# A change to a kernel

A Trainium2 kernel in Tile for eight cores. Each change is traced through the code before it is run; then its result is given, and at the end why.

## The inputs

From the reference program:

~~~python
kernel_name = 'mk_adaln_ffn_d1_seqx_r8_fa4d2c'
_drawn_inputs = setup_float32
def setup_float32(seed: int=0):
    np.random.seed(seed)
    _w = jnp.asarray
    def _rec_inputs():
        import jax
        import jax.numpy as jnp
        _rk = jax.random.key(0)
        x = -0.000125 + 0.9999 * jax.random.normal(jax.random.fold_in(_rk, 1), (128, 32, 512), jnp.float32)
        _lenS = 32 - jax.random.randint(jax.random.fold_in(_rk, 7), (128,), 0, max(1, 32 // 4) + 1, jnp.int32)
        _lenS2 = 32 - jax.random.randint(jax.random.fold_in(_rk, 8), (128,), 0, max(1, 32 // 4) + 1, jnp.int32)
        cond_128 = 0.0061147 + 1.02565 * jax.random.normal(jax.random.fold_in(_rk, 11), (128, 128), jnp.float32)
        fside_S_0 = -0.022604 + 0.987366 * jax.random.normal(jax.random.fold_in(_rk, 12), (32,), jnp.float32)
        return (x, cond_128, fside_S_0)
    x, cond_128, fside_S_0 = _rec_inputs()
    def _L0_cond_setup():
        import jax, jax.numpy as jnp
        import numpy as np
        from jax import lax
        N, C_IN, L = (32, 32, 512)
        C_OUT, K, GROUPS = (32, 9, 4)
        C_DIM, PAD, STRIDE = (128, 4, 1)
        key = jax.random.key(0)
        k1, k2, k3, k4, k5 = jax.random.split(key, 5)
        x = jax.random.normal(k1, (N, C_IN, L), dtype=jnp.float32)
        c = jax.random.normal(k2, (N, C_DIM), dtype=jnp.float32)
        weight = jax.random.normal(k3, (C_OUT, C_IN // GROUPS, K), dtype=jnp.float32)
        c_weight = jax.random.normal(k4, (C_OUT, C_DIM), dtype=jnp.float32)
        bias = jax.random.normal(k5, (C_OUT,), dtype=jnp.float32)
        return {'x': x, 'c': c, 'weight': weight, 'c_weight': c_weight, 'bias': bias}
    _L0_cond_all = _L0_cond_setup()
    _L0_cond_in = {k: v for k, v in _L0_cond_all.items() if k in ('weight', 'c_weight')}
    del _L0_cond_all
    def _L0_ffn_setup():
        import jax, jax.numpy as jnp
        import numpy as np
        D = 512
        F = 1376
        B, S = (4, 256)
        key = jax.random.key(0)
        k_x, k_g, k_u, k_d = jax.random.split(key, 4)
        scale = 0.02
        return {'x': jax.random.normal(k_x, (B, S, D), dtype=jnp.float32), 'W_gate': jax.random.normal(k_g, (F, D), dtype=jnp.float32) * scale, 'W_up': jax.random.normal(k_u, (F, D), dtype=jnp.float32) * scale, 'W_down': jax.random.normal(k_d, (D, F), dtype=jnp.float32) * scale}
    _L0_ffn_all = _L0_ffn_setup()
    _L0_ffn_in = {k: v for k, v in _L0_ffn_all.items() if k in ('W_gate', 'W_up', 'W_down')}
    del _L0_ffn_all
    return {'x': x, 'cond_128': cond_128, 'fside_S_0': fside_S_0, 'L0_cond_weight': _L0_cond_in['weight'], 'L0_cond_c_weight': _L0_cond_in['c_weight'], 'L0_ffn_W_gate': _L0_ffn_in['W_gate'], 'L0_ffn_W_up': _L0_ffn_in['W_up'], 'L0_ffn_W_down': _L0_ffn_in['W_down']}
def setup_float32(seed=0):
    import zlib
    import numpy as np
    out = dict(_drawn_inputs(seed))
    spreads = {}
    factors = {}
    for name, (base, spread) in spreads.items():
        noise = np.random.default_rng([zlib.crc32(name.encode()), seed]).standard_normal(out[name].shape)
        drawn = base * np.exp(spread * noise) if base else spread * noise
        out[name] = jnp.asarray(drawn.astype(out[name].dtype))
    for name, factor in factors.items():
        out[name] = (out[name] * factor).astype(out[name].dtype)
    return out
def setup_inputs():
    return {k: jnp.asarray(v).astype(jnp.bfloat16) for k, v in setup_float32(0).items()}
~~~

## The kernel

This version passes the check below.

~~~python
from concourse import mybir
import concourse.bass as bass
from concourse.libnrt import PhysicalAddress, get_dma_mask_from_physical, logical_to_physical_core_id
BF = mybir.dt.bfloat16
F32 = mybir.dt.float32
ALU = mybir.AluOpType
ACTF = mybir.ActivationFunctionType
ENG = mybir.EngineType
NT = 11
TA = 384
def input_shard_spec():
    ax = ("core_a", "core_b", "hbm")
    return {"x": (ax, None, None), "cond_128": (ax, None), "L0_ffn_W_down": (ax, None)}
def kernel(tc, ins, outs):
    nc = tc.nc
    x, cond, bias = ins["x"], ins["cond_128"], ins["fside_S_0"]
    cw, ctxw = ins["L0_cond_weight"], ins["L0_cond_c_weight"]
    wg, wu, wd = ins["L0_ffn_W_gate"], ins["L0_ffn_W_up"], ins["L0_ffn_W_down"]
    ov = outs[0][:, :, :].rearrange("(r t n) c l -> t (n c) r l", r=8, t=4)
    with (
        tc.sbuf_pool(name="sb", bufs=1) as sb,
        tc.sbuf_pool(name="wk", bufs=3) as wk,
        tc.psum_pool(name="ps", bufs=2) as ps,
    ):
        mask = sb.tile([32, 4], BF, name="mask")
        ident = sb.tile([128, 128], BF, name="ident")
        cwn = sb.tile([32, 8, 9], BF, name="cwn")
        condn = sb.tile([16, 128], BF, name="condn")
        ctxn = sb.tile([32, 128], BF, name="ctxn")
        brow = sb.tile([1, 32], BF, name="brow")
        e1 = sb.tile([32, 9, 4, 8], BF, name="e1")
        e2 = sb.tile([32, 15, 32], BF, name="e2")
        wp = sb.tile([128, 5, 2, 2, 32], BF, name="wp")
        wp4 = sb.tile([128, 3, 4, 32], BF, name="wp4")
        ones = sb.tile([1, 128], BF, name="ones")
        sgd = sb.tile([1, 128], BF, name="sgd")
        tps = sb.tile([128, 48], BF, name="tps")
        sv = sb.tile([128, 512], F32, name="sv")
        ht = sb.tile([128, 4, 512], BF, name="ht")
        zero = sb.tile([128, 512], BF, name="zero")
        xr = [sb.tile([128, 4 if c in (1, 2) else 2, 520], BF, name=f"xr{c}") for c in range(4)]
        nat = {k: sb.tile([128, 512], BF, name=f"nat{k}") for k in "gu"}
        own = {m: sb.tile([128, 512], BF, name=f"own{m}") for m in "gu"}
        allw = {m: sb.tile([128, 8, 512], BF, name=f"all{m}") for m in "gu"}
        late = {(m, t): sb.tile([128, 4, 128], BF, name=f"late{m}{t}") for t in (8, 9, 10) for m in "gu"}
        latet = {(m, t): sb.tile([128, 4, 4, 32], BF, name=f"latet{m}{t}") for t in (8, 9, 10) for m in "gu"}
        wdn = sb.tile([128, 2, 352], BF, name="wdn")
        wdm = sb.tile([128, 704], BF, name="wdm")
        wdt = sb.tile([128, 8, 704], BF, name="wdt")
        xn = sb.tile([128, 4, 512], BF, name="xn")
        sg = [sb.tile([128, TA], BF, name=f"sg{t}") for t in range(NT)]
        acta = [sb.tile([128, TA], BF, name=f"acta{t}") for t in range(NT)]
        actb = sb.tile([128, NT, 512 - TA], BF, name="actb")
        ys = [sb.tile([128, 256], BF, name=f"ys{k}") for k in range(8)]
        lands = [sb.tile([128, 8, 256], BF, name=f"land{k}") for k in range(8)]
        shared = [l[:] for l in lands] + [allw["g"][:], allw["u"][:], wdt[:]]
        with tc.collective(replica_groups=[list(range(8))], shared_outs=shared, sems=11) as cc:
            with tc.manual_schedule():
                for c in range(4):
                    nc.vector.memset(xr[c][:, :, 0:4], 0.0)
                    nc.vector.memset(xr[c][:, :, 512:520], 0.0)
                nc.vector.memset(mask[:], 1.0)
                nc.vector.memset(ident[:], 1.0)
                nc.vector.memset(zero[:], 0.0)
                nc.vector.memset(e2[:, 0:3], 0.0)
                nc.vector.memset(e2[:, 12:15], 0.0)
                nc.vector.memset(wp[:], 0.0)
                nc.vector.memset(ones[:], 1.0)
                for m in "gu":
                    nc.vector.memset(late[m, 10][:], 0.0)
                for base, cm, st in ((0, 1, -8), (7, -1, 8)):
                    nc.gpsimd.affine_select(
                        out=mask[:], in_=mask[:], compare_op=ALU.is_ge, fill=0.0,
                        base=base, pattern=[[st, 4]], channel_multiplier=cm,
                    )
                def load_x(c):
                    xc = x[4 * c : 4 * c + 4]
                    if c in (1, 2):
                        nc.sync.dma_start(out=xr[c][0:32, :, 4:516], in_=xc.rearrange("n c l -> c n l"))
                    else:
                        xc = xc.rearrange("(pr n) c l -> (n c) pr l", n=2)
                        nc.sync.dma_start(out=xr[c][0:64, :, 4:516], in_=xc)
                        if c == 3:
                            nc.sync.dma_start(out=xr[c][64:128, :, 3:515], in_=xc)
                def shift(c):
                    if c == 0:
                        nc.vector.tensor_copy(xr[c][64:128, :, 0:519], xr[c][0:64, :, 1:520])
                    else:
                        nc.vector.tensor_copy(xr[c][32:64, :, 0:519], xr[c][0:32, :, 1:520])
                        nc.vector.tensor_copy(xr[c][64:128, :, 0:518], xr[c][0:64, :, 2:520])
                rows = {m: w[:, :].rearrange("(a f) d -> a f d", a=4) for m, w in (("g", wg), ("u", wu))}
                quad = {m: w[:, :].rearrange("(a f) d -> f a d", a=4) for m, w in (("g", wg), ("u", wu))}
                nc.sync.dma_start(out=cwn[:], in_=cw[:, :, :])
                pid = nc.scalar.partition_id()
                load_x(0)
                nc.gpsimd.dma_start(out=ctxn[:], in_=ctxw[:, :])
                nc.gpsimd.dma_start(out=condn[:], in_=cond[:, :])
                nc.gpsimd.dma_start(out=brow[:], in_=bias[:].rearrange("(o c) -> o c", o=1))
                nc.gpsimd.memset(wdn[:, :, 344:352], 0.0)
                nc.gpsimd.affine_select(
                    out=ident[:], in_=ident[:], compare_op=ALU.is_equal, fill=0.0,
                    base=0, pattern=[[-1, 128]], channel_multiplier=1,
                )
                own_rows = {m: rows[m][:, bass.ds(pid * 32, 32), :] for m in "gu"}
                nc.scalar.dma_start(out=nat["g"][:], in_=own_rows["g"])
                for c in (1, 2, 3):
                    load_x(c)
                nc.scalar.dma_start(out=nat["u"][:], in_=own_rows["u"])
                nc.scalar.activation(sgd[:], ones[:], ACTF.Silu)
                for db in range(2):
                    nc.sync.dma_start(
                        out=wdn[:, db, 0:344],
                        in_=wd[32 * db : 32 * db + 32, :].rearrange("j (a f) -> a j f", a=4),
                    )
                for t in (8, 9, 10):
                    nj = 32 if t < 10 else 24
                    for m in "gu":
                        for q in range(4):
                            nc.sync.dma_start(
                                out=late[m, t][32 * q : 32 * q + nj],
                                in_=quad[m][32 * t : 32 * t + nj, :, 128 * q : 128 * q + 128],
                            )
                nc.sync.dma_start(out=xn[:], in_=x[:, :, :].rearrange("(t n) c l -> (n c) t l", t=4))
                warm = ps.tile([128, 512], F32, name="warm", tag="pg")
                for _ in range(6):
                    nc.tensor.matmul(warm[:], zero[:, 0:128], zero[:], start=True, stop=True)
                nc.vector.tensor_tensor(
                    e1[:],
                    cwn[:].rearrange("c i k -> c k i").unsqueeze(2).broadcast_to([32, 9, 4, 8]),
                    mask[:].unsqueeze(1).unsqueeze(3).broadcast_to([32, 9, 4, 8]),
                    ALU.mult,
                )
                nc.vector.transpose(
                    e2[:, 3:12].rearrange("p k c -> p (k c)"), e1[:].rearrange("p k g i -> p (k g i)")
                )
                shift(0)
                for j in range(2):
                    src = e2[:, j + 2 : j + 12, :].rearrange("c (p r) o -> c p r o", r=2)
                    for n in range(2):
                        q = 2 * j + n
                        nc.vector.tensor_copy(wp[32 * q : 32 * q + 32, :, :, n, :], src)
                for j in range(4):
                    nc.gpsimd.tensor_copy(
                        wp4[32 * j : 32 * j + 32].rearrange("p b s c -> p (b s) c"), e2[:, j : j + 12, :]
                    )
                def conv(c, prs=(0, 1), hp=None):
                    if hp is None:
                        hp = ps.tile([128, 4, 128], F32, name="hp", tag=("h", "h", "pg", "pu")[c])
                    if c in (0, 3):
                        for pr in prs:
                            for h in range(2):
                                for p in range(5):
                                    base = 2 * h + 2 * p
                                    nc.tensor.matmul(
                                        hp[:, 2 - 2 * h : 4 - 2 * h, 64 * pr : 64 * pr + 64],
                                        xr[c][:, pr, base : base + 509 : 4],
                                        wp[:, p].rearrange("p r n c -> p (r n c)"),
                                        start=(p == 0),
                                        stop=(p == 4),
                                    )
                    else:
                        for n in range(4):
                            for p in range(3):
                                nc.tensor.matmul(
                                    hp[:, :, 32 * n : 32 * n + 32],
                                    xr[c][:, n, 4 * p : 4 * p + 509 : 4],
                                    wp4[:, p].rearrange("p s c -> p (s c)"),
                                    start=(p == 0),
                                    stop=(p == 2),
                                )
                    return hp
                def evac(c, hp):
                    nc.vector.tensor_tensor(
                        ht[:, :, 128 * c : 128 * c + 128],
                        hp[:],
                        sv[:, 128 * c : 128 * c + 128].unsqueeze(1).broadcast_to([128, 4, 128]),
                        ALU.add,
                    )
                def petrans(src, tag):
                    pt = ps.tile([128, 512], BF, name="pt", tag=tag)
                    for b in range(4):
                        nc.tensor.transpose(pt[:, 128 * b : 128 * b + 128], src[:, b:512:4], ident[:])
                    return pt
                ptg = petrans(nat["g"], "pu")
                nc.vector.tensor_copy(own["g"][:], ptg[:])
                tp = ps.tile([128, 48], BF, name="tp", tag="y")
                nc.tensor.transpose(tp[:, 0:32], ctxn[:], ident[0:32, 0:32])
                nc.tensor.transpose(tp[:, 32:48], condn[:], ident[0:16, 0:16])
                nc.scalar.copy(tps[:], tp[:])
                shift(1)
                shift(2)
                hp0 = conv(0)
                sp = ps.tile([128, 16, 32], F32, name="sp", tag="y")
                nc.tensor.matmul(
                    sp[:], ones[:], brow[:].unsqueeze(1).broadcast_to([1, 16, 32]), start=True, stop=False
                )
                for n in range(16):
                    nc.tensor.matmul(
                        sp[:, n, :],
                        tps[:, 32 + n : 33 + n].broadcast_to([128, 128]),
                        tps[:, 0:32],
                        start=False,
                        stop=(n == 15),
                    )
                nc.scalar.copy(sv[:], sp[:].rearrange("p n c -> p (n c)"))
                ptu = petrans(nat["u"], "pu")
                nc.scalar.copy(own["u"][:], ptu[:])
                hp1 = conv(1)
                hp3 = conv(3, [0])
                hp2 = conv(2)
                conv(3, [1], hp3)
                evac(0, hp0)
                evac(1, hp1)
                evac(2, hp2)
                evac(3, hp3)
                def late_trans(m, t):
                    nc.vector.transpose(latet[m, t][:], late[m, t][:].rearrange("p a (i b) -> p b a i", b=4))
                for m, t in (("g", 8), ("u", 8), ("g", 9), ("u", 9)):
                    late_trans(m, t)
                nc.vector.transpose(
                    wdm[:].rearrange("p (t b j) -> p t b j", b=2, j=32),
                    wdn[:].rearrange("p b (t i) -> p t b i", i=32),
                )
                pat = "R p f -> S p R f"
                cc.remote_dma_broadcast_einops(allw["g"][:], own["g"][:], remote_sem=cc.sems[8], repeat=pat)
                cc.remote_dma_broadcast_einops(allw["u"][:], own["u"][:], remote_sem=cc.sems[9], repeat=pat)
                cc.wait_inc(cc.sems[8], 16, acquire=[allw["g"][:]])
                cc.wait_inc(cc.sems[9], 16, acquire=[allw["u"][:]])
                cc.remote_dma_broadcast_einops(wdt[:], wdm[:], remote_sem=cc.sems[10], repeat=pat)
                cc.wait_inc(cc.sems[10], 16, acquire=[wdt[:]])
                def lhs(m, t, b):
                    if t < 8:
                        return allw[m][:, t, 128 * b : 128 * b + 128]
                    return latet[m, t][:, b].rearrange("p a i -> p (a i)")
                def proj(m, t, out, lo, hi):
                    for b in range(4):
                        nc.tensor.matmul(out, lhs(m, t, b), ht[:, 3 - b, lo:hi], start=(b == 0), stop=(b == 3))
                def gate_a(t):
                    pt = ps.tile([128, TA], F32, name="pg", tag="pg")
                    proj("g", t, pt[:], 0, TA)
                    nc.scalar.activation(sg[t][:], pt[:], ACTF.Silu)
                def up_a(t):
                    pt = ps.tile([128, TA], F32, name="pu", tag=("pu", "pg")[t % 2 if t < 8 else 0])
                    proj("u", t, pt[:], 0, TA)
                    nc.vector.tensor_tensor(acta[t][:], sg[t][:], pt[:], ALU.mult)
                for t in range(8):
                    gate_a(t)
                for t in range(8):
                    up_a(t)
                    if t == 3:
                        late_trans("g", 10)
                    if t == 5:
                        late_trans("u", 10)
                for t in (8, 9, 10):
                    gate_a(t)
                    up_a(t)
                def down(k):
                    i, dh = k // 2, k % 2
                    py = ps.tile([128, 256], F32, name="py", tag="y")
                    for t in range(NT):
                        a = acta[t][:, 128 * i : 128 * i + 128] if i < 3 else actb[:, t, :]
                        nc.tensor.matmul(
                            py[:],
                            a,
                            wdt[:, 4 * dh : 4 * dh + 4, 64 * t : 64 * t + 64],
                            start=(t == 0),
                            stop=(t == NT - 1),
                        )
                    nc.vector.tensor_tensor(ys[k][:], py[:], xn[:, i, 256 * dh : 256 * dh + 256], ALU.add)
                for k in range(6):
                    down(k)
                for ts in (range(0, 4), range(4, 8), range(8, NT)):
                    n = len(ts)
                    pb = {}
                    for m in "gu":
                        pt = ps.tile([128, 4, 128], F32, name=f"p{m}", tag=f"p{m}")
                        for e, t in enumerate(ts):
                            proj(m, t, pt[:, e, :], TA, 512)
                        pb[m] = pt
                    sb_ = wk.tile([128, 4, 128], BF, name="sgb")
                    nc.scalar.activation(sb_[:, 0:n], pb["g"][:, 0:n], ACTF.Silu)
                    nc.vector.tensor_tensor(actb[:, ts[0] : ts[0] + n], sb_[:, 0:n], pb["u"][:, 0:n], ALU.mult)
                for k in range(6, 8):
                    down(k)
            for arm in tc.SwitchCoreId([ENG.Pool, ENG.SP], n=128):
                rank = arm.logical % 8
                base = arm.logical - rank
                if rank == 0:
                    cc.wait_entry_barrier(synchronizes=[lands[0][:]])
                    for k in range(8):
                        i, dh = k // 2, k % 2
                        nc.sync.dma_start(out=ov[i][:, 0, 256 * dh : 256 * dh + 256], in_=ys[k][:])
                        tot = sum(
                            bin(
                                get_dma_mask_from_physical(
                                    logical_to_physical_core_id(base + r, arm.node_id_4, trn_type="TRN2"),
                                    logical_to_physical_core_id(base, arm.node_id_4, trn_type="TRN2"),
                                )
                            ).count("1")
                            for r in range(1, 8)
                        )
                        cc.wait_inc(cc.sems[k], tot, acquire=[lands[k][:]])
                        nc.sync.dma_start(
                            out=ov[i][:, 1:8, 256 * dh : 256 * dh + 256], in_=lands[k][:, 1:8, :]
                        )
                else:
                    pd = logical_to_physical_core_id(base, arm.node_id_4, trn_type="TRN2")
                    pa = PhysicalAddress.from_phys(pd, node_id=arm.node_id_4)
                    mask = get_dma_mask_from_physical(arm.pa.phys, pd)
                    for k in range(8):
                        cc.remote_dma(
                            lands[k][:, rank, :],
                            ys[k][:],
                            remote_sem=cc.sems[k],
                            pid=pa.pnc,
                            routing_id=pa.rid,
                            dma_engine_mask=mask,
                        )
~~~

## The check

Each version is built for the chip and then run in the instruction-level simulator with its race detector on. The run must end, and the outputs must be finite and agree with the reference within bounds. A version can fail by a data race, a semaphore race, a deadlock, NaN or inf, wrong values, a read of memory that it has not written, or a refusal by the build. The simulator fills memory that was never written with NaN and refuses most reads of bytes that still belong to an earlier tile. Tile gives a tile its slot at its first write; tiles of one tag take their slots in the order in which the code first writes them, while other ready work may be reordered; a deadlock over slots is found when the kernel is built.

## Change 1, to the kernel above

~~~diff
--- before.py
+++ after.py
@@ -27,7 +27,7 @@
         cwn = sb.tile([32, 8, 9], BF, name="cwn")
         condn = sb.tile([16, 128], BF, name="condn")
         ctxn = sb.tile([32, 128], BF, name="ctxn")
-        brow = sb.tile([1, 32], BF, name="brow")
+        brow = sb.tile([128, 32], BF, name="brow")
         e1 = sb.tile([32, 9, 4, 8], BF, name="e1")
         e2 = sb.tile([32, 15, 32], BF, name="e2")
         wp = sb.tile([128, 5, 2, 2, 32], BF, name="wp")
@@ -38,7 +38,7 @@
         sv = sb.tile([128, 512], F32, name="sv")
         ht = sb.tile([128, 4, 512], BF, name="ht")
         zero = sb.tile([128, 512], BF, name="zero")
-        xr = [sb.tile([128, 4 if c in (1, 2) else 2, 520], BF, name=f"xr{c}") for c in range(4)]
+        xr = [sb.tile([128, 4 if c else 2, 520], BF, name=f"xr{c}") for c in range(4)]
         nat = {k: sb.tile([128, 512], BF, name=f"nat{k}") for k in "gu"}
         own = {m: sb.tile([128, 512], BF, name=f"own{m}") for m in "gu"}
         allw = {m: sb.tile([128, 8, 512], BF, name=f"all{m}") for m in "gu"}
@@ -56,16 +56,19 @@
         shared = [l[:] for l in lands] + [allw["g"][:], allw["u"][:], wdt[:]]
         with tc.collective(replica_groups=[list(range(8))], shared_outs=shared, sems=11) as cc:
             with tc.manual_schedule():
-                for c in range(4):
+                def pads(c):
                     nc.vector.memset(xr[c][:, :, 0:4], 0.0)
                     nc.vector.memset(xr[c][:, :, 512:520], 0.0)
+                pads(0)
                 nc.vector.memset(mask[:], 1.0)
                 nc.vector.memset(ident[:], 1.0)
                 nc.vector.memset(zero[:], 0.0)
+                nc.vector.memset(ones[:], 1.0)
+                for c in (1, 2, 3):
+                    pads(c)
                 nc.vector.memset(e2[:, 0:3], 0.0)
                 nc.vector.memset(e2[:, 12:15], 0.0)
                 nc.vector.memset(wp[:], 0.0)
-                nc.vector.memset(ones[:], 1.0)
                 for m in "gu":
                     nc.vector.memset(late[m, 10][:], 0.0)
                 for base, cm, st in ((0, 1, -8), (7, -1, 8)):
@@ -75,16 +78,19 @@
                     )
                 def load_x(c):
                     xc = x[4 * c : 4 * c + 4]
-                    if c in (1, 2):
+                    if c:
                         nc.sync.dma_start(out=xr[c][0:32, :, 4:516], in_=xc.rearrange("n c l -> c n l"))
+                        if c == 3:
+                            nc.sync.dma_start(out=xr[c][32:64, :, 3:515], in_=xc.rearrange("n c l -> c n l"))
                     else:
-                        xc = xc.rearrange("(pr n) c l -> (n c) pr l", n=2)
-                        nc.sync.dma_start(out=xr[c][0:64, :, 4:516], in_=xc)
-                        if c == 3:
-                            nc.sync.dma_start(out=xr[c][64:128, :, 3:515], in_=xc)
+                        nc.sync.dma_start(
+                            out=xr[c][0:64, :, 4:516], in_=xc.rearrange("(pr n) c l -> (n c) pr l", n=2)
+                        )
                 def shift(c):
                     if c == 0:
                         nc.vector.tensor_copy(xr[c][64:128, :, 0:519], xr[c][0:64, :, 1:520])
+                    elif c == 3:
+                        nc.scalar.copy(xr[c][64:128, :, 0:518], xr[c][0:64, :, 2:520])
                     else:
                         nc.vector.tensor_copy(xr[c][32:64, :, 0:519], xr[c][0:32, :, 1:520])
                         nc.vector.tensor_copy(xr[c][64:128, :, 0:518], xr[c][0:64, :, 2:520])
@@ -95,7 +101,7 @@
                 load_x(0)
                 nc.gpsimd.dma_start(out=ctxn[:], in_=ctxw[:, :])
                 nc.gpsimd.dma_start(out=condn[:], in_=cond[:, :])
-                nc.gpsimd.dma_start(out=brow[:], in_=bias[:].rearrange("(o c) -> o c", o=1))
+                nc.gpsimd.dma_start(out=brow[:], in_=bias[:].unsqueeze(0).broadcast_to([128, 32]))
                 nc.gpsimd.memset(wdn[:, :, 344:352], 0.0)
                 nc.gpsimd.affine_select(
                     out=ident[:], in_=ident[:], compare_op=ALU.is_equal, fill=0.0,
@@ -122,7 +128,7 @@
                             )
                 nc.sync.dma_start(out=xn[:], in_=x[:, :, :].rearrange("(t n) c l -> (n c) t l", t=4))
                 warm = ps.tile([128, 512], F32, name="warm", tag="pg")
-                for _ in range(6):
+                for _ in range(5):
                     nc.tensor.matmul(warm[:], zero[:, 0:128], zero[:], start=True, stop=True)
                 nc.vector.tensor_tensor(
                     e1[:],
@@ -146,7 +152,7 @@
                 def conv(c, prs=(0, 1), hp=None):
                     if hp is None:
                         hp = ps.tile([128, 4, 128], F32, name="hp", tag=("h", "h", "pg", "pu")[c])
-                    if c in (0, 3):
+                    if c == 0:
                         for pr in prs:
                             for h in range(2):
                                 for p in range(5):
@@ -182,33 +188,36 @@
                         nc.tensor.transpose(pt[:, 128 * b : 128 * b + 128], src[:, b:512:4], ident[:])
                     return pt
                 ptg = petrans(nat["g"], "pu")
-                nc.vector.tensor_copy(own["g"][:], ptg[:])
+                nc.scalar.copy(own["g"][:], ptg[:])
+                shift(1)
+                shift(2)
+                hp0 = conv(0, [0])
                 tp = ps.tile([128, 48], BF, name="tp", tag="y")
                 nc.tensor.transpose(tp[:, 0:32], ctxn[:], ident[0:32, 0:32])
                 nc.tensor.transpose(tp[:, 32:48], condn[:], ident[0:16, 0:16])
                 nc.scalar.copy(tps[:], tp[:])
-                shift(1)
-                shift(2)
-                hp0 = conv(0)
+                conv(0, [1], hp0)
                 sp = ps.tile([128, 16, 32], F32, name="sp", tag="y")
-                nc.tensor.matmul(
-                    sp[:], ones[:], brow[:].unsqueeze(1).broadcast_to([1, 16, 32]), start=True, stop=False
-                )
                 for n in range(16):
                     nc.tensor.matmul(
                         sp[:, n, :],
                         tps[:, 32 + n : 33 + n].broadcast_to([128, 128]),
                         tps[:, 0:32],
-                        start=False,
-                        stop=(n == 15),
-                    )
-                nc.scalar.copy(sv[:], sp[:].rearrange("p n c -> p (n c)"))
+                        start=True,
+                        stop=True,
+                    )
+                nc.gpsimd.tensor_tensor(
+                    sv[:].rearrange("p (n c) -> p n c", c=32),
+                    sp[:],
+                    brow[:].unsqueeze(1).broadcast_to([128, 16, 32]),
+                    ALU.add,
+                )
                 ptu = petrans(nat["u"], "pu")
+                shift(3)
                 nc.scalar.copy(own["u"][:], ptu[:])
                 hp1 = conv(1)
-                hp3 = conv(3, [0])
                 hp2 = conv(2)
-                conv(3, [1], hp3)
+                hp3 = conv(3)
                 evac(0, hp0)
                 evac(1, hp1)
                 evac(2, hp2)
~~~

### Trace

1. The hunks in order.
- `brow` grows from `[1, 32]` to `[128, 32]` BF.
- `xr[3]` grows from 2 to 4 in its middle dimension, so all of `xr[1..3]` are `[128, 4, 520]`.
- The pad memsets move into `pads(c)`; `ones` is memset earlier.
- `load_x(3)` now loads partitions 0:32 at columns 4:516 and 32:64 at columns 3:515. `load_x(0)` keeps its form.
- `shift(3)` is new: a ScalarE copy from 0:64 to 64:128.
- The `brow` load is a broadcast DMA on the gpsimd queue.
- Warm matmuls go from 6 to 5, on tag `pg`.
- `conv` uses the paired path only for c == 0; c == 3 takes the `wp4` path.
- `own["g"]` is evacuated by ScalarE, shifts 1 and 2 move up, `conv(0)` is split around `tp`, and the bias matmul into `sp` goes.
- `sp` is evacuated into `sv` by `nc.gpsimd.tensor_tensor`.
- `shift(3)` follows `ptu`; `conv(3)` runs whole, after `conv(2)`.

2. Space. `brow` adds nothing to the bytes per partition if the allocator reserves a row on all 128 partitions. `xr[3]` adds 2*520*2 = 2080 bytes per partition. An estimate of the rest:
- `lands`: 8 * 8*256*2 = 32768; `ys`: 8*512 = 4096.
- `allw`: 2*8192 = 16384; `wdt`: 8*704*2 = 11264; `late` and `latet`: 12*1024 = 12288.
- `sg` and `acta`: 22*768 = 16896; `actb`: 11*128*2 = 2816; `ht` and `xn`: 8192; `xr`: 2080+3*4160 = 14560.
- The rest is below 20 KiB.

The sum is near 135 KiB against about 208 KiB. Space closes.

3. Pads. `pads(3)` zeroes columns 0:4 and 512:520 on all 128 partitions and four images. The load to 0:32 writes 4:516, overlapping the pad in 512:516; the memset comes first in code, so Tile's write-after-write dependency orders the DMA behind it. The load to 32:64 writes 3:515, overlapping column 3 and columns 512:515, and is ordered likewise. For row j=0 the sample l sits at column l+4, for row j=1 at l+3. Column 515 in 32:64 stays zero, which is correct, since it stands for l=512.

4. `shift(3)` reads 0:64 columns 2:520 and writes 64:128 columns 0:518. Partitions 64:96 then hold a shift by 2 and 96:128 a shift by 3 (1 from the load, 2 from the copy). Columns 518:520 of 64:128 keep zero from `pads`. The width is 518 on both sides, with source `[64,4,518]` equal to destination `[64,4,518]`. The ranges are disjoint in partitions, and the source is written before the read. ScalarE may read and write SBUF with a start at partition 64 or 0. This has the same content as the vector version for c = 1, 2.

5. `conv(3)` on `wp4`: for n in 0..3, p in 0..2, `xr[3][:, n, 4p:4p+509:4]`. At p=2 the slice is 8:517:4, whose last index is 516. Column 516 is within 520. For s, `wp4[32j]` holds `e2[:, j:j+12]`; tap index k+3 = j+4b+s. Output order s matches `evac`'s `ht[:, s, 128c...]`, as with c = 1, 2. Paired output columns were 64*pr + 32*n + channel, which equals 32 times the image index; the new 32*n is the same layout. Values agree.

6. Tag order. `hp` tags: c=0 and c=1 on `h`, c=2 on `pg`, c=3 on `pu`. Before: ptg (`pu`), tp (`y`), hp0 (`h`), sp (`y`), ptu (`pu`), hp1, hp3 (`pu`), hp2 (`pg`). After, the first writes are ptg, hp0, tp, sp, ptu, hp1, hp2, hp3. On `pu`: ptg, ptu, hp3, two slots; hp3 needs ptg released, which follows the ScalarE copy into `own["g"]`. No cycle arises. The eight banks are four tags times two, unchanged.

7. ScalarE order. The queue runs the nat loads, Silu, the copy of `own["g"]`, the copy of `tps`, then `shift(3)` and the copy of `own["u"]`. `own["g"]` waits on `ptg`, which waits on `nat["g"]` and `ident`; neither needs a later ScalarE op. `shift(3)` waits on the sync DMAs only. Does `ptu`'s release stand behind `shift(3)` with a loop? `shift(3)` does not depend on PE, so no.

8. Split of `conv(0)`: hp0 columns 0:64 of each row first, then 64:128. Do start flags of the second half spoil the first? `start=True` clears bits, not data, and the first half's groups are finished (stop at p=4). The transposes between them write the `y` bank, not hp0's. The new starts in conv 3 by n behave as in c = 1. These close.

9. `sp` without the bias matmul. Each n now has `start=True, stop=True` on columns 32n:32n+32; each is a single matmul, overwriting its own 32 columns and clearing bits only. All 512 columns are written by n=0..15. The data are sound up to that point.

10. Evacuation of `sp`. The new line is `nc.gpsimd.tensor_tensor(sv..., sp[:], brow[:]..., ALU.add)`. `sp` comes from `ps.tile([128, 16, 32], F32, name="sp", tag="y")`, with `ps = tc.psum_pool(...)`. So a GpSimd instruction has an input operand in PSUM. Is that legal? The Trainium skill, on PSUM, says GpSimd has neither read nor write ports to PSUM, and that any GpSimd op with a PSUM operand fails the back end's verifier ("GPSIMD Instructions cannot access PSUM"). Does anything reroute it? The engine is named explicitly as `nc.gpsimd`, not `nc.any`, so Tile's choice of engine does not apply. The line is not conditional; it is traced once in every build. It therefore meets a refusal before any data are simulated.

11. Remaining places. The `brow` broadcast load has a step of 0 on the DRAM source, which a source may have; the destination names each element once. `brow` is written before its read at the add. `ones` is still needed by `sgd`'s Silu and is written before it. The warm tile at 5 trips still writes all of its bank on each trip. The semaphores and the tail of remote DMAs are untouched. The shapes of the add agree: `sv` viewed as `[128,16,32]`, `sp` the same, `brow` broadcast to it.

12. Weighing. Loads, shifts, convolution layout, slots and start flags all hold. The one fault is the GpSimd read of `sp` in PSUM, certain on every schedule and met at build. The forecast is a refusal by the build on that operand.

Verdict before the run: the build refuses it (chance of passing: 3 in 100).

### Result

The version was refused by the build.

~~~text
ValueError: I-320 (InstTensorTensor): ins[0], tensor 'sp_303', is in PSUM, which the Pool engine (nc.gpsimd) cannot read or write, and the compiler refuses it. Issue this instruction on nc.vector or nc.scalar, or give it a tensor in SBUF
~~~

## Trying a fix

Step 10 found this fault. The message's `ins[0]`, tensor `sp_303`, is `sp`, taken from `tc.psum_pool`, and I-320 is the add issued on `nc.gpsimd`. The repair supplies an engine that reads PSUM and adds two tensors: `nc.vector`. No other printed Pool instruction names PSUM.

~~~diff
--- before.py
+++ after.py
@@ -207,5 +207,5 @@
                         stop=True,
                     )
-                nc.gpsimd.tensor_tensor(
+                nc.vector.tensor_tensor(
                     sv[:].rearrange("p (n c) -> p n c", c=32),
                     sp[:],
~~~

VectorE may take one input from PSUM, and `brow` and `sv` lie in SBUF, so the refusal goes. The add now stands on the vector queue between `shift(2)` and `evac(0, hp0)`; it waits for `sp`, whose producers need no later vector instruction, so no loop arises. Space and slots are unchanged. The small remaining risk is a second fault in `shift(3)` or the new `conv(3)` layout, which the refusal hid; both agree with images 1 and 2. Chance of passing: 93 in 100.

The patched version passed the check.

The run confirms that VectorE may do this add; the patched version was not run on a chip. The patch cures the fault and adds no order beyond the add's own place on the vector queue. It gives up only the placing of the add on Pool. The forecast's "both agree with images 1 and 2" is false: `c` counts groups of four images, so the match is with groups 1 and 2.

## Why change 1 failed

The deciding rule is that the Pool engine can neither read nor write PSUM; the build's message and the Trainium skill's PSUM page both give it. It depends on no schedule or data. Before the change, `nc.scalar.copy(sv[:], sp[:].rearrange("p n c -> p (n c)"))` protected the evacuation: ScalarE may read PSUM, and the bias was already summed into the bank by a matmul.

On a chip. The build refuses this version, so no program exists and nothing reaches a chip.

The trace in hindsight. The forecast was right, and step 10 decided it.

Step 7 is false where it says "`shift(3)` waits on the sync DMAs only". The copy also reads columns 516:520 of partitions 0:64 and overwrites 64:128, which VectorE's `pads(3)` memsets write, so it depends on those too. No cycle follows from that.

The patched version keeps every other line of the change, and its run ended with outputs within bounds. The check therefore accepts them together: `shift(3)` on ScalarE, the two `load_x(3)` loads, `conv(3)` on `wp4`, the split `conv(0)`, the broadcast load of `brow`, and the sixteen `start=True, stop=True` matmuls of step 9. None was tested alone. The trace named no second fault, and none showed.

To carry over. When a change moves an instruction to `nc.gpsimd`, look up the pool of every operand: a tile from `psum_pool` can be neither read nor written there, so the evacuation must stay on VectorE or ScalarE.
